# A change to a kernel

A Trainium2 kernel in raw Bass. Each change is traced through the code before it is run; then its result is given, and at the end why.

## The inputs

The reference program's inputs, by name, type and shape:

~~~text
x: float32 [2, 512, 128]
ctx_768: float32 [2, 32, 96]
mask_BxS_bf0: bool [2, 512]
mask_BxS2_bf0: bool [2, 32]
L0_xattn_ln1_w: float32 [128]
L0_xattn_ln1_b: float32 [128]
L0_xattn_qkv_w: float32 [128, 384]
L0_xattn_qkv_b: float32 [384]
L0_xattn_proj_w: float32 [128, 128]
L0_xattn_proj_b: float32 [128]
L0_xattn_ln2_w: float32 [128]
L0_xattn_ln2_b: float32 [128]
L0_xattn_q_w: float32 [128, 128]
L0_xattn_q_b: float32 [128]
L0_xattn_k_w: float32 [96, 128]
L0_xattn_k_b: float32 [128]
L0_xattn_v_w: float32 [96, 128]
L0_xattn_v_b: float32 [128]
L0_xattn_out_w: float32 [128, 128]
L0_xattn_out_b: float32 [128]
L0_xattn_ln3_w: float32 [128]
L0_xattn_ln3_b: float32 [128]
L0_xattn_mlp1_w: float32 [128, 512]
L0_xattn_mlp1_b: float32 [512]
L0_xattn_mlp2_w: float32 [512, 128]
L0_xattn_mlp2_b: float32 [128]
L1_xattn_Wq1: float32 [128, 1024]
L1_xattn_Wk1: float32 [128, 1024]
L1_xattn_Wv1: float32 [128, 1024]
L1_xattn_Wo1: float32 [1024, 128]
L1_xattn_bo1: float32 [128]
L1_xattn_Wq2: float32 [128, 1024]
L1_xattn_Wk2: float32 [96, 1024]
L1_xattn_Wv2: float32 [96, 1024]
L1_xattn_Wo2: float32 [1024, 128]
L1_xattn_bo2: float32 [128]
L1_xattn_Wp: float32 [128, 1024]
L1_xattn_bp: float32 [1024]
L1_xattn_W2: float32 [512, 128]
L1_xattn_b2: float32 [128]
L1_xattn_g1: float32 [128]
L1_xattn_be1: float32 [128]
L1_xattn_g2: float32 [128]
L1_xattn_be2: float32 [128]
L1_xattn_g3: float32 [128]
L1_xattn_be3: float32 [128]
L2_xattn_wq1: float32 [1024, 128]
L2_xattn_wk1: float32 [1024, 128]
L2_xattn_wv1: float32 [1024, 128]
L2_xattn_wo1: float32 [128, 1024]
L2_xattn_bo1: float32 [128]
L2_xattn_wq2: float32 [1024, 128]
L2_xattn_wk2: float32 [1024, 96]
L2_xattn_wv2: float32 [1024, 96]
L2_xattn_wo2: float32 [128, 1024]
L2_xattn_bo2: float32 [128]
L2_xattn_w_geglu: float32 [1024, 128]
L2_xattn_b_geglu: float32 [1024]
L2_xattn_w_ffout: float32 [128, 512]
L2_xattn_b_ffout: float32 [128]
L2_xattn_ln1_g: float32 [128]
L2_xattn_ln1_b: float32 [128]
L2_xattn_ln2_g: float32 [128]
L2_xattn_ln2_b: float32 [128]
L2_xattn_ln3_g: float32 [128]
L2_xattn_ln3_b: float32 [128]
L3_xattn_n1_w: float32 [128]
L3_xattn_n1_b: float32 [128]
L3_xattn_n2_w: float32 [128]
L3_xattn_n2_b: float32 [128]
L3_xattn_n3_w: float32 [128]
L3_xattn_n3_b: float32 [128]
L3_xattn_q1_w: float32 [128, 1024]
L3_xattn_k1_w: float32 [128, 1024]
L3_xattn_v1_w: float32 [128, 1024]
L3_xattn_o1_w: float32 [1024, 128]
L3_xattn_o1_b: float32 [128]
L3_xattn_q2_w: float32 [128, 1024]
L3_xattn_k2_w: float32 [96, 1024]
L3_xattn_v2_w: float32 [96, 1024]
L3_xattn_o2_w: float32 [1024, 128]
L3_xattn_o2_b: float32 [128]
L3_xattn_ff1_w: float32 [128, 1024]
L3_xattn_ff1_b: float32 [1024]
L3_xattn_ff2_w: float32 [512, 128]
L3_xattn_ff2_b: float32 [128]
~~~

## The kernel

This version passes the check below. Parts that the changes do not touch are left out, as marked.

~~~python
import concourse.bass as bass
from concourse import mybir
from contextlib import ExitStack
B, T, C = 2, 512, 128
NT = B * T // 128
TB = T // 128
S, CE = 32, 96
H = 16
D0 = C // H
D = 64
HID = 512
FC = HID // 128
# ... lines 13 to 17 left out
LOOP_LAYERS = 3
HALVES = LOOP_LAYERS * B
# ... lines 20 to 31 left out
class Steps:
    def __init__(self, engine, semaphore):
        self.engine, self.semaphore, self.n = engine, semaphore, 0
    def add(self, instruction):
        instruction.then_inc(self.semaphore, 1)
        self.n += 1
    def wait(self):
        self.engine.wait_ge(self.semaphore, self.n)
# ... lines 40 to 48 left out
def decoder_stack_kernel(nc, x_in, ctx_t, tgt_mask, enc_mask, consts, w0_qk, w0, wk0, vec0, rows0,
# ... lines 50 to 58 left out
    out_dram = out.rearrange("b (t p) c -> p (b t) c", p=128)
    ctx = ExitStack()
    with ctx:
# ... lines 62 to 66 left out
        xhat = sb("xhat", [128, TB, C])
        hT = sb("hT", [128, NT * 128])
# ... lines 69 to 71 left out
        mv = sb("mv", [128, NT, 2])
        veps = sb("veps", [128, NT])
        rstd = sb("rstd", [128, NT])
        shift = sb("shift", [128, NT])
        less = sb("less", [128, NT])
        mhalf = sb("mhalf", [128, NT])
        eps = sb("eps", [128, NT])
        minus = sb("minus", [128, NT])
        cst = sb("cst", [128, 128 + 128 + 4 + H])
        ident, tri = cst[:, 0:128], cst[:, 128:256]
# ... lines 82 to 93 left out
        w_p, w_2 = wf[:, 0:2 * HID], wf[:, 2 * HID:].rearrange("p (j c) -> p j c", j=FC)
# ... lines 95 to 121 left out
        Gm = sb("Gm", [128, B, H * S])
        Um = sb("Um", [128, B, 4, C])
# ... lines 124 to 133 left out
        U4 = late[:, 0:FC * T].rearrange("p (j t) -> p j t", j=FC)
# ... lines 135 to 156 left out
        P2_last = room[:, 0:TB * T].rearrange("p (t j n) -> p t j n", t=TB, j=4)
# ... lines 158 to 163 left out
        pool_pad, dve_pad, act_pad = sb("pool_pad", [128, 1]), sb("dve_pad", [128, 1]), sb("act_pad", [128, 1])
        km8 = sb("km8", [128, NT], u8)
        keep = sb("keep", [128, NT])
        ps = ctx.enter_context(nc.psum_tensor("ps", [128, 8, 512], f32))
# ... lines 168 to 175 left out
        ln_var, ln_rstd, ln_xhat = sem("ln_var"), sem("ln_rstd"), sem("ln_xhat")
        ln_turned, ln_hT, ln_hi, ln_lo = sem("ln_turned"), sem("ln_hT"), sem("ln_hi"), sem("ln_lo")
        bias_added = sem("bias_added")
# ... lines 179 to 200 left out
        op_ready, o_done = sem("op_ready"), sem("o_done")
        kv2_ready, kv2_done = sem("kv2_ready"), sem("kv2_done")
        g_ready, g_done, u_ready, u_done = sem("g_ready"), sem("g_done"), sem("u_ready"), sem("u_done")
        c_ready, c_sub, c_exp, c_rec, c_norm = sem("c_ready"), sem("c_sub"), sem("c_exp"), sem("c_rec"), sem("c_norm")
        ct_ready, ct_done, co_ready, c_added = sem("ct_ready"), sem("ct_done"), sem("co_ready"), sem("c_added")
        f_ready, f_gelu, f_u = sem("f_ready"), sem("f_gelu"), sem("f_u")
        fo_ready, ff_added = sem("fo_ready"), sem("ff_added")
        stored = sem("stored")
        block = ctx.enter_context(nc.Block())
        ATTN, CROSS, FF = range(3)
        S0, M0, X_BANK, O_BANK, F0, F1 = 0, 2, 4, 5, 6, 7
        def layer_of(g):
            return g // B
        def batch_of(g):
            return g % B
        def ln_nth(h, part):
            return B + 3 * (h + B) + (part - 1) % 3 + 1 - (h == HALVES - 1)
        def bias_nth(h, part):
            if h == FIRST and part != ATTN:
                return B + part
            return 3 * h + (13, 8, 9)[part]
        def nth(h, n=1, i=0):
            return (h + B) * n + i + 1
        def w_nth(l, i):
            return 1 if l == 0 else 1 + (l - 1) * PAIRS + i + 1
        def f_nth(h, value, j):
            if h < 0:
                return (h + B) * FC + j + 1
            return B * FC + h * 2 * FC + (j // 2) * 4 + 2 * value + j % 2 + 1
        FIRST = -B
        NEXT_WEIGHTS = ((), (), (), (0, 1), (2, 3), (4, 5), (6, 7), ())
        FIRST_GATE_BANK = (F0, F1, M0, M0 + 1)
        LAST = HALVES - 1
        LAST_GATE, LAST_VALUE = (1, 2, 4, 6), (3, 5, 7, 8)
        LAST_VALUE_BANK = (X_BANK, O_BANK, F1, S0)
        LAST_TURN_BANK = (F1, X_BANK, O_BANK, F1)
        def last_f(n):
            return f_nth(LAST, 0, 0) - 1 + n
        def of_v(l, i):
            return wvo[:, l % 2, i, 0:C]
        def of_out(l, i):
# ... lines 242 to 247 stand in the diff
            return slice((b * TB + t) * 128, (b * TB + t + 1) * 128)
        def cross_bias_row(h):
            return r0[:, 2, :] if h < 0 else rl[:, layer_of(h) % 2, 1, :]
        def ff_bias_row(h):
            return r0[:, 3, :] if h < 0 else rl[:, layer_of(h) % 2, 2, :]
# ... lines 253 to 260 left out
        def maxima_bank(r):
            return (M0, M0 + 1, S0, S0 + 1)[r % 4] if r < ROUNDS0 else M0 + r % 2
# ... lines 263 to 267 left out
        def _(sp):
            sp.dma_start(cst[:, :], consts).then_inc(consts_loaded, 16)
            sp.dma_start(v0[:, :], vec0).then_inc(consts_loaded, 16)
            sp.dma_start(wqk[:, :], w0_qk[0, :, :]).then_inc(wqk_loaded, 16)
            sp.dma_start(wf[:, :], w0).then_inc(w0_loaded, 16)
            sp.dma_start(r0[:, :, :], rows0.partition_broadcast(128)).then_inc(w0_loaded, 16)
            sp.dma_start(ctxT[:, :], ctx_t).then_inc(w0_loaded, 16)
            sp.dma_start(wkv0, wk0).then_inc(w0_loaded, 16)
            def attn_weights(l):
                return w_attn[l, :, :].rearrange("p (i n) -> p i n", i=PAIRS)
            def qk_weights(l):
                sp.dma_start(wraw[:, :, :], attn_weights(l)[:, :, 0:2 * C]).then_inc(wa_loaded, 16)
            def vo_weights(l):
                sp.dma_start(wvo[:, l % 2, :, :], attn_weights(l)[:, :, 2 * C:4 * C]).then_inc(wvo_loaded, 16)
# ... lines 282 to 286 left out
            def vectors(l):
                sp.dma_start(vl[:, l % 2, :], vec[l, :, :]).then_inc(vec_loaded, 16)
                sp.dma_start(rl[:, l % 2, :, :], rows[l, :, :].partition_broadcast(128)).then_inc(vec_loaded, 16)
            def ff_weights(l):
                sp.dma_start(wf[:, :], w_ff[l, :, :]).then_inc(ff_loaded, 16)
            def spread_keys(u):
                sp.wait_ge(k0_done, u + 1)
                sp.wait_ge(zeroed_kz, 1)
                if u >= RING:
                    sp.wait_ge(s0_exp, step0(u - RING + 1, 0))
                for j in range(G0):
                    own = slice(32 * j, 32 * j + 32)
                    sp.dma_start(KZ[own, u % RING, j, :].bitcast(f32), KX0[own, :].bitcast(f32)).then_inc(kz_done, 16)
            def group_weights(u):
                sp.wait_ge(q0_hi, u)
                sp.wait_ge(shift_done, u)
                sp.dma_start(wqk[:, :], w0_qk[group0(u), :, :]).then_inc(wqk_loaded, 16)
# ... lines 304 to 313 left out
            sp.wait_ge(w_lo, w_nth(0, PAIRS - 1))
            qk_weights(1)
            sp.wait_ge(o0_ready, UNITS0)
            vo_weights(0)
            sp.wait_ge(ff_added, B)
            vo_weights(1)
            ff_weights(0)
            sp.wait_ge(u_ready, B + 2)
            cross_weights(1)
            sp.wait_ge(w_lo, w_nth(1, PAIRS - 1))
            qk_weights(2)
            sp.wait_ge(op_ready, nth(1))
            vo_weights(2)
            sp.wait_ge(ff_added, B + 2)
            vectors(2)
            ff_weights(1)
            sp.wait_ge(u_ready, B + 4)
# ... lines 331 to 340 stand in the diff
            pool.memset(ones_r[:, :].bitcast(f32), 1.0).then_inc(ones_written, 1)
            with nc.allow_non_contiguous_dma(reason="a mask of one byte per token, tokens onto partitions"):
                pool.dma_start(km8[:, :], tgt_mask.rearrange("b (t p) -> p (b t)", p=128)).then_inc(masks_loaded, 16)
            pool.dma_start(tm8[:, :, :], tgt_mask.rearrange("(a b) t -> a b t", a=1)).then_inc(masks_loaded, 16)
            pool.dma_start(em8[:, :, :], enc_mask.rearrange("(a b) s -> a b s", a=1)).then_inc(masks_loaded, 16)
            pool.memset(mhalf[:, :], -0.5).then_inc(zeroed, 1)
            pool.memset(eps[:, :], EPS).then_inc(zeroed, 1)
            pool.memset(minus[:, :], -1.0).then_inc(zeroed, 1)
            pool.memset(pool_pad[:, :], 0.0).then_inc(pad_written, 1)
            pool.memset(onehot[:, :], 0.0).then_inc(zeroed, 1)
            pool.memset(sel[:, :], 0.0).then_inc(zeroed, 1)
            for part in mcol0:
                pool.memset(part, 0.0).then_inc(zeroed, 1)
            pool.wait_ge(zeroed, 7)
# ... lines 355 to 369 stand in the diff
                                   row.unsqueeze(1).to_broadcast([128, TB, C]), ALU.add).then_inc(bias_added, 1)
            def shifts(u):
                pool.wait_ge(wqk_loaded, 16 * (u + 1))
                pool.wait_ge(consts_loaded, 32)
                pool.tensor_tensor(qk_shift[:, :], wqk[:, 256:258],
                                   cst[:, 256:260].rearrange("p (n w) -> p n w", w=2)[:, :, 1], ALU.mult)\
                    .then_inc(shift_done, 1)
            def zero_diagonal(u, s):
                pool.wait_ge(s0_exp, step0(u, SCORED0[s]))
                pool.wait_ge(pad_written, u * TB + s + 1)
                pool.tensor_tensor(pool_pad[:, :], mhalf[:, 0:1], mhalf[:, 0:1], ALU.add).then_inc(pad_written, 1)
# ... lines 381 to 383 left out
            def fold_context0():
                yield 3
                pool.wait_ge(kv2_done, 2)
                for b in range(B):
                    for src, dst in ((K2T, Kc), (V2T, Vc)):
                        ins = pool.tensor_tensor(dst[:, b, :].rearrange("p (h s) -> p h s", s=S),
                                                 src[:, b * S:(b + 1) * S].unsqueeze(1).to_broadcast([128, H, S]),
                                                 head_mask.unsqueeze(2).to_broadcast([128, H, S]), ALU.mult)
                    ins.then_inc(blocks_done, 1)
                    yield 6
            def hT_lo(g):
                b = batch_of(g)
                pool.wait_ge(ln_hT, ln_nth(g - B, ATTN))
# ... lines 397 to 403 left out
            def first_weights_lo():
                for i in range(PAIRS):
                    yield 17 + i
                    pool.wait_ge(w_hi, 1)
                    ins = pool.tensor_tensor(Wl[:, i, :], wraw[:, i, :], Wh[:, i, :].bitcast(f32), ALU.subtract)
                ins.then_inc(w_lo, 1)
            def first_tail():
# ... lines 411 to 415 left out
                for t, place in enumerate((7, 8, 10, 11)):
# ... lines 417 to 419 left out
                    pool.tensor_tensor(p, p, crec[:, t % 2, :].unsqueeze(2).to_broadcast([128, H, S]),
                                       ALU.mult).then_inc(c_norm, 1)
# ... lines 422 to 429 left out
            def tail(h):
# ... lines 431 to 436 left out
                bias_of(ln_nth(h, CROSS), b, cross_bias_row(h))
                for t in range(TB):
# ... lines 439 to 441 left out
                    pool.tensor_tensor(p, p, crec[:, t % 2, :].unsqueeze(2).to_broadcast([128, H, S]),
                                       ALU.mult).then_inc(c_norm, 1)
                yield 12.5
                rstd_of(ln_nth(h, FF), b)
                yield 14.5
                bias_of(ln_nth(h, FF), b, ff_bias_row(h))
                yield 17
                pool.wait_ge(vec_loaded, 32 * max(2, layer_of(h - 1) + 2))
                bias_of(ln_nth(h - 1, ATTN), batch_of(h - 1), rl[:, (layer_of(h - 1) + 1) % 2, 0, :])
                if l + 1 < LOOP_LAYERS:
                    yield 20
                    rstd_of(ln_nth(h, ATTN), b)
                    yield 22
# ... lines 455 to 469 stand in the diff
                pool.memset(late[:, 0:4 * T], 0.0).then_inc(zeroed_b, 1)
            def key_sum(c, s):
                pool.wait_ge(s_exp, 4 * c + s + 1)
                if s == 1:
                    if c >= 1:
                        pool.wait_ge(l_ready, c)
                    pool.tensor_tensor(Psum[:, :, :], Pt[:, c % 2, 0, :, :], Pt[:, c % 2, 1, :, :], ALU.add)\
                        .then_inc(p_part if c < COUPLES - 1 else p_sum, 1)
                else:
                    pool.wait_ge(p_part, 2 * c + s - 1)
                    ins = pool.tensor_tensor(Psum[:, :, :], Psum[:, :, :], Pt[:, c % 2, s, :, :], ALU.add)
                    ins.then_inc(p_part if s == 2 else p_sum, 1)
# ... lines 482 to 485 left out
            def normalise(c):
# ... lines 487 to 490 left out
                pool.tensor_tensor(On[:, c % PAIRS, :], Osb, spread[:, :], ALU.mult).then_inc(o_norm, 1)
# ... lines 492 to 545 left out
        def _(act):
            for b in range(B):
                act.dma_start(x[:, rows_of(b), :], x_dram[:, rows_of(b), :]).then_inc(x_loaded[b], 16)
            act.wait_ge(zeroed, 1)
            act.activation(act_pad[:, :], mhalf[:, 0:1], ACT.Exp)
            def normalise_rows(nth_ln, b):
                act.wait_ge(ln_rstd, nth_ln)
                if nth_ln > 1:
                    act.wait_ge(ln_turned, nth_ln - 1)
                for n in range(b * TB, (b + 1) * TB):
                    ins = act.activation(xhat[:, n % TB, :], x[:, n, :], ACT.Identity, bias=shift[:, n:n + 1],
                                         scale=rstd[:, n:n + 1])
                ins.then_inc(ln_xhat, 1)
            def finish_turn(nth_ln, b, bank, scale, bias, split=False):
                act.wait_ge(ln_turned, nth_ln)
                if split:
                    act.activation(hTh[:, cols_of(b)], ps[:, bank, :], ACT.Identity, bias=bias, scale=scale)\
                       .then_inc(ln_hi, 1)
                act.activation(hT[:, cols_of(b)], ps[:, bank, :], ACT.Identity, bias=bias, scale=scale)\
                   .then_inc(ln_hT, 1)
            def k_out0(u):
# ... lines 567 to 571 left out
                act.activation(Xt, ps[:, X_BANK, :], ACT.Identity, bias=qk_shift[:, 1:2], scale=tK).then_inc(k0_hi, 1)
            def q_out0(u):
# ... lines 574 to 576 left out
                act.activation(Xt, ps[:, X_BANK, :], ACT.Identity, bias=qk_shift[:, 0:1], scale=tQ).then_inc(q0_hi, 1)
            def exps0(u, k):
# ... lines 579 to 589 left out
                act.activation(dst, src, ACT.Exp, scale=SCALE0).then_inc(s0_exp, 1)
            def sums_out0(u):
                act.wait_ge(o0_ready, u + 1)
                act.activation(OS, ps[:, O_BANK, :], ACT.Copy).then_inc(o0_copied, 1)
            def early():
# ... lines 595 to 601 left out
                for i in range(0, PAIRS, 2):
                    yield 13 + i // 2
                    act.wait_ge(wa_loaded, 16)
                    ins = act.activation(Wh[:, i:i + 2, :], wraw[:, i:i + 2, :], ACT.Copy)
                ins.then_inc(w_hi, 1)
                for b in range(B):
                    yield 24 + b
                    act.wait_ge(g_ready, b + 1)
                    act.activation(Gm[:, b, :], ps[:, F0, :], ACT.Copy).then_inc(g_done, 1)
# ... lines 611 to 615 left out
            def first_tail():
# ... lines 617 to 624 left out
                def exp(t):
                    act.wait_ge(c_sub, nth(h, TB, t))
                    act.activation(E4[:, t, :], E4[:, t, :], ACT.Exp, scale=SCALE0).then_inc(c_exp, 1)
                def turned(t):
                    act.wait_ge(ct_ready, nth(h, TB, t))
                    if t >= 2:
                        act.wait_ge(co_ready, nth(h, TB, t - 2))
# ... lines 632 to 644 left out
                for j in range(FC):
                    act.wait_ge(f_ready, f_nth(h, 0, j))
                    act.activation(U4[:, j, :], ps[:, FIRST_GATE_BANK[j], :], ACT.Gelu, bias=v0[:, 6 + j:7 + j])\
                       .then_inc(f_gelu, 1)
# ... lines 649 to 653 left out
            def tail(h):
# ... lines 655 to 664 left out
                def exp(t):
                    act.wait_ge(c_sub, nth(h, TB, t))
                    act.activation(E4[:, t, :], E4[:, t, :], ACT.Exp, scale=SCALE0 if l < 0 else SCALE)\
                       .then_inc(c_exp, 1)
                def turned(t):
                    act.wait_ge(ct_ready, nth(h, TB, t))
                    if t >= 2:
                        act.wait_ge(co_ready, nth(h, TB, t - 2))
# ... lines 673 to 688 left out
                def gelu(j):
                    act.wait_ge(f_ready, f_nth(h, 0, j))
                    if l < 0:
                        act.activation(U4[:, j, :], ps[:, F0 + j % 2, :], ACT.Gelu, bias=v[:, 6 + j:7 + j])\
                           .then_inc(f_gelu, 1)
                    else:
                        act.activation(G2[:, j % 2, :], ps[:, F0 + j % 2, :], ACT.Gelu, bias=v[:, 10 + j:11 + j])\
                           .then_inc(f_gelu, 1)
# ... lines 697 to 702 left out
                if l + 1 < LOOP_LAYERS:
                    yield 20
                    normalise_rows(ln_nth(h, ATTN), b)
                    yield 21
                    act.wait_ge(vec_loaded, 32 * max(2, l + 2))
                    after = vl[:, (l + 1) % 2, :]
                    finish_turn(ln_nth(h, ATTN), b, F1, after[:, 0:1], after[:, 1:2], split=True)
# ... lines 710 to 717 stand in the diff
                def turned(t):
                    act.wait_ge(ct_ready, nth(h, TB, t))
                    act.activation(P2_last[:, t, :, :].rearrange("p j t -> p (j t)"), ps[:, LAST_TURN_BANK[t], :],
                                   ACT.Copy).then_inc(ct_done, 1)
                exp(0)
                exp(1)
                exp(2)
                turned(0)
# ... lines 726 to 733 stand in the diff
                       .then_inc(f_gelu, 1)
            def fold_context(l):
                yield 24
                act.wait_ge(zeroed_b, l + 1)
                for n, dst in enumerate((K2b, V2b)):
                    act.wait_ge(kv2_ready, 1 + l * 2 + n + 1)
                    for e in range(2):
                        half = slice(64 * e, 64 * e + 64)
                        ins = act.activation(
                            dst[half, :, :, e * S:(e + 1) * S].rearrange("p j b s -> p (j b) s"),
                            ps[half, F0 + n, :].rearrange("p (k s) -> p k s", s=S), ACT.Copy)
                    ins.then_inc(kv2_done, 1)
                yield 26
                for r in range(2):
                    act.wait_ge(g_ready, B + l * 2 + r + 1)
                    for b in range(B):
                        src = ps[:, F0 + r, :].rearrange("p (j b n) -> p j b n", b=B, n=2 * S)[:, :, b, :]
                        half = Gm[:, b, r * 256:(r + 1) * 256].rearrange("p (j n) -> p j n", n=2 * S)
                        ins = act.activation(half, src, ACT.Copy)
                    ins.then_inc(g_done, 1)
# ... lines 754 to 761 left out
            def k_out(c):
# ... lines 763 to 766 left out
                act.activation(QK[:, c % RING, KHI, :], ps[:, X_BANK, :], ACT.Copy).then_inc(k_hi, 1)
# ... lines 768 to 770 left out
            def q_out(c):
                act.wait_ge(q_ready, c + 1)
                act.activation(QK[:, c % RING, QHI, :], ps[:, X_BANK, :], ACT.Copy).then_inc(q_hi, 1)
# ... lines 774 to 777 left out
            def exps(c, s):
# ... lines 779 to 781 left out
                act.activation(Pt[:, c % 2, s, :, :], ps[:, S0:S0 + 2, :], ACT.Exp, scale=SCALE).then_inc(s_exp, 1)
            def sums_out(c):
# ... lines 784 to 786 left out
                act.activation(Osb, ps[:, O_BANK, :], ACT.Copy).then_inc(o_copied, 1)
# ... lines 788 to 822 left out
            for g in range(HALVES):
                l, b = layer_of(g), batch_of(g)
                fill = ahead if g == 0 else Filler(tail(g - 1), *([fold_context(l)] if b == 0 else []))
                for i in range(PAIRS):
# ... lines 827 to 845 left out
                    if b == 1 and l + 1 < LOOP_LAYERS:
                        for pair in NEXT_WEIGHTS[i]:
                            weights_hi(l + 1, pair)
                fill.rest()
            sums_out(COUPLES - 1)
            last_tail()
        @block.vector
# ... lines 853 to 865 stand in the diff
                dve.wait_ge(k0_hi, u + 1)
                if u >= 1:
                    dve.wait_ge(kz_done, 64 * u)
                dve.scalar_tensor_tensor(out=KX0, in0=XH.bitcast(f32), scalar=sK, in1=Xt,
                                         op0=ALU.mult, op1=ALU.add).then_inc(k0_done, 1)
            def q_part(u):
                dve.wait_ge(q0_hi, u + 1)
                dve.scalar_tensor_tensor(out=QX0[u % 2], in0=XH.bitcast(f32), scalar=sQ, in1=Xt,
                                         op0=ALU.mult, op1=ALU.add).then_inc(q0_done, 1)
            mcol0_heads = [part.rearrange("p t (j r) -> p t j r", r=32) for part in mcol0]
# ... lines 876 to 882 left out
            def build_maxima0(u):
                dve.wait_ge(m0_ready, u + 1)
                dve.wait_ge(q0_done, u + 1)
                dve.tensor_tensor(QM[:, u % 2, :], ps[:, X_BANK, :], QX0[u % 2].bitcast(f32), ALU.add)\
                   .then_inc(m0_done, 1)
            def outputs0(u):
# ... lines 889 to 892 left out
                steps.wait()
                cols = slice(group0(u) * G0 * D0, (group0(u) + 1) * G0 * D0)
                for t in range(TB):
                    ins = dve.tensor_tensor(O0[:, batch0(u) * TB + t, cols].rearrange("p (j d) -> p j d", d=D0),
                                            o[:, t, :, 0:D0], r[:, t, :].unsqueeze(2).to_broadcast([128, G0, D0]),
                                            ALU.mult)
                ins.then_inc(o0_done, 1)
            def values0(b):
# ... lines 901 to 903 left out
                for t in range(TB):
                    ins = dve.tensor_tensor(Vpad[:, b * TB + t, :, 0:D0],
# ... lines 906 to 908 left out
                steps.wait()
                for t in range(TB):
# ... lines 911 to 913 left out
                    ins = dve.tensor_tensor(Vpad[:, n, :, D0], keep[:, n:n + 1].to_broadcast([128, H]),
                                            keep[:, n:n + 1].to_broadcast([128, H]), ALU.mult)
                ins.then_inc(v0_done, 1)
            def early():
# ... lines 918 to 922 left out
                steps.wait()
                steps.add(dve.tensor_reduce(poison[:, 0:B], keepn[:, :, :], X, ALU.add))
                steps.wait()
                steps.add(dve.reciprocal(poison[:, B:2 * B], poison[:, 0:B]))
                steps.wait()
                steps.add(dve.tensor_scalar(poison[:, 2 * B:3 * B], poison[:, B:2 * B], 0.0, None, ALU.mult))
                for b in range(B):
# ... lines 930 to 934 left out
                    steps.wait()
                    dve.tensor_scalar(cross_bias[:, b, :], cross_bias[:, b, :], poison[:, 2 * B + b:2 * B + b + 1],
                                      None, ALU.add).then_inc(cross_bias_done, 1)
            def first_tail():
                h, b = FIRST, batch_of(FIRST)
                def add_rows():
                    return dve.tensor_tensor(x[:, rows_of(b), :], ps[:, F0, :].rearrange("p (t c) -> p t c", c=C),
                                             x[:, rows_of(b), :], ALU.add)
                yield 1
                dve.wait_ge(op_ready, nth(h))
                dve.wait_ge(bias_added, b + 1)
                add_rows().then_inc(o_done, 1)
                ln_stats(b, o_done, nth(h))
                def centre(t):
                    dve.wait_ge(c_ready, nth(h, TB, t))
                    sc = ps[:, F0 + t % 2, :].rearrange("p (h s) -> p h s", s=S)
                    steps.add(dve.tensor_reduce(cmax[:, t % 2, :], sc, X, ALU.max))
                    steps.wait()
                    dve.tensor_tensor(E4[:, t, :].rearrange("p (h s) -> p h s", s=S), sc,
                                      cmax[:, t % 2, :].unsqueeze(2).to_broadcast([128, H, S]),
                                      ALU.subtract).then_inc(c_sub, 1)
                def sums(t):
# ... lines 957 to 959 left out
                    steps.wait()
# ... lines 961 to 978 left out
                dve.wait_ge(co_ready, nth(h, TB, TB - 1))
                dve.wait_ge(bias_added, bias_nth(h, CROSS))
                add_rows().then_inc(c_added, 1)
                ln_stats(b, c_added, nth(h))
                yield 18
                dve.wait_ge(fo_ready, nth(h))
                dve.wait_ge(bias_added, bias_nth(h, FF))
                add_rows().then_inc(ff_added, 1)
                ln_stats(b, ff_added, nth(h))
            def tail(h):
                l, b = layer_of(h), batch_of(h)
                def add_rows():
                    return dve.tensor_tensor(x[:, rows_of(b), :], ps[:, F0, :].rearrange("p (t c) -> p t c", c=C),
                                             x[:, rows_of(b), :], ALU.add)
                yield 2
                dve.wait_ge(op_ready, nth(h))
                dve.wait_ge(bias_added, b + 1 if l < 0 else bias_nth(h - B, ATTN))
                add_rows().then_inc(o_done, 1)
                ln_stats(b, o_done, nth(h))
                def centre(t):
                    dve.wait_ge(c_ready, nth(h, TB, t))
                    sc = ps[:, F0 + t % 2, :].rearrange("p (h s) -> p h s", s=S)
                    steps.add(dve.tensor_reduce(cmax[:, t % 2, :], sc, X, ALU.max))
                    steps.wait()
                    dve.tensor_tensor(E4[:, t, :].rearrange("p (h s) -> p h s", s=S), sc,
                                      cmax[:, t % 2, :].unsqueeze(2).to_broadcast([128, H, S]),
                                      ALU.subtract).then_inc(c_sub, 1)
                def sums(t):
# ... lines 1007 to 1009 left out
                    steps.wait()
# ... lines 1011 to 1027 left out
                dve.wait_ge(co_ready, nth(h, TB, TB - 1))
                dve.wait_ge(bias_added, bias_nth(h, CROSS))
                add_rows().then_inc(c_added, 1)
                ln_stats(b, c_added, nth(h))
                def gated(j):
                    dve.wait_ge(f_gelu, nth(h, FC, j))
                    dve.wait_ge(f_ready, f_nth(h, 1, j))
                    dve.scalar_tensor_tensor(out=U4[:, j, :], in0=ps[:, F0 + j % 2, :],
                                             scalar=vl[:, l % 2, 6 + j:7 + j], in1=G2[:, j % 2, :],
                                             op0=ALU.add, op1=ALU.mult).then_inc(f_u, 1)
# ... lines 1038 to 1045 left out
                dve.wait_ge(fo_ready, nth(h))
                dve.wait_ge(bias_added, bias_nth(h, FF))
                add_rows().then_inc(ff_added, 1)
                if l + 1 < LOOP_LAYERS:
                    ln_stats(b, ff_added, nth(h))
            def last_sums():
                c = COUPLES - 1
                dve.wait_ge(s_exp, 4 * c + 4)
                dve.wait_ge(fo_ready, nth(LAST - 1))
                dve.tensor_tensor(Psum_last, Pt[:, c % 2, 2, :, :], Pt[:, c % 2, 3, :, :], ALU.add)\
                   .then_inc(p_late, 1)
            def last_normalise():
                c = COUPLES - 1
                dve.wait_ge(o_copied, c + 1)
                dve.wait_ge(l_spread, c + 1)
                dve.wait_ge(o_norm, c)
# ... lines 1062 to 1074 stand in the diff
                    steps.add(dve.tensor_reduce(cmax[:, t % 2, :], sc, X, ALU.max))
                    steps.wait()
                    dve.tensor_tensor(E4[:, t, :].rearrange("p (h s) -> p h s", s=S), sc,
                                      cmax[:, t % 2, :].unsqueeze(2).to_broadcast([128, H, S]),
                                      ALU.subtract).then_inc(c_sub, 1)
                def sums(t):
                    dve.wait_ge(c_exp, nth(h, TB, t))
                    steps.add(dve.tensor_reduce(csum[:, t % 2, :], E4[:, t, :].rearrange("p (h s) -> p h s", s=S),
                                                X, ALU.add))
                    steps.wait()
# ... lines 1085 to 1087 left out
                centre(0)
                centre(1)
                sums(0)
                centre(2)
                sums(1)
# ... lines 1093 to 1111 stand in the diff
                                  QK[:, c % RING, KHI, 0:128].bitcast(f32), ALU.subtract)
                dve.tensor_tensor(K_step[:, c % 2, :], ps[:, X_BANK, 128:T], K_step[:, c % 2, :], ALU.subtract).then_inc(k_cut, 1)
            def q_rest(c):
                dve.wait_ge(q_hi, c + 1)
                dve.tensor_tensor(QK[:, c % RING, QLO, :], ps[:, X_BANK, :], QK[:, c % RING, QHI, :].bitcast(f32),
                                  ALU.subtract).then_inc(q_lo, 1)
            def maxima(c, t):
                dve.wait_ge(d_ready, 4 * c + t + 1)
                dve.tensor_reduce(mcol[:, :, t], ps[:, M0:M0 + 2, :], X, ALU.max, negate=True).then_inc(d_max, 1)
            def build_maxima(c):
                dve.wait_ge(m_ready, c + 1)
                dve.tensor_tensor(QM[0:D + TB, c % 2, :].rearrange("p (t q) -> p t q", t=TB),
                                  ps[0:D + TB, M0, 0:128].unsqueeze(1).to_broadcast([D + TB, TB, 128]),
                                  sel[0:D + TB, :].unsqueeze(2).to_broadcast([D + TB, TB, 128]), ALU.mult)\
                   .then_inc(m_built, 1)
            def inverse_sums(c):
                dve.wait_ge(l_ready, c + 1)
                dve.transpose(Lt[:, 0:T // 2], ps[:, X_BANK, 0:T // 2]).then_inc(l_turned, 1)
# ... lines 1130 to 1149 left out
            dve.tensor_scalar(tmr[:, :, :], tm8[:, :, :], -BIG, None, ALU.mult).then_inc(masks_done, 1)
            steps.add(dve.tensor_scalar(keep[:, :], km8[:, :], -1.0, 1.0, ALU.mult, ALU.add))
            dve.tensor_copy(ident_bf[:, :], ident).then_inc(bf_done, 1)
# ... lines 1153 to 1168 left out
            for e in range(2):
                own = slice(64 * e, 64 * e + TB)
                dve.tensor_copy(sel[own, :], ident[own, own]).then_inc(sel_done, 1)
# ... lines 1172 to 1238 left out
        def _(pe):
            def idle_ones(bank, count):
                for _ in range(count):
                    pe.matmul(ps[:, bank, :].rearrange("p (n r) -> p n r", n=TB), ones_r[:, :],
                              ones_r[:, :].unsqueeze(1).to_broadcast([128, TB, 128]), start=True, stop=True)
            def turn_rows(nth_ln, b, bank):
                pe.wait_ge(ln_xhat, nth_ln)
                for t in range(TB):
                    mm = pe.transpose(ps[:, bank, t * 128:(t + 1) * 128], xhat[:, t, :], ident)
                mm.then_inc(ln_turned, 1)
# ... lines 1249 to 1261 left out
            def row_max0(r):
# ... lines 1263 to 1269 left out
                w, bank = (t + 1) * 128, maxima_bank(r)
# ... lines 1271 to 1286 left out
            def scores0(u, k):
# ... lines 1288 to 1292 left out
                for m, j in enumerate(heads):
                    bank, at = S0 + m // per_bank, m % per_bank * n
# ... lines 1295 to 1423 left out
            def tail(h):
# ... lines 1425 to 1474 left out
                def scores_of(t):
                    if t == 0:
                        pe.wait_ge(ln_hT, ln_nth(h, CROSS))
                        pe.wait_ge(o_done, nth(h))
                    if t >= 2:
                        pe.wait_ge(c_sub, nth(h, TB, t - 2))
# ... lines 1481 to 1484 left out
                    mm.then_inc(c_ready, 1)
                def turn(t):
                    pe.wait_ge(c_norm, nth(h, TB, t))
                    if t == 0:
                        pe.wait_ge(c_sub, nth(h, TB, TB - 1))
# ... lines 1490 to 1494 left out
                def outs(t):
# ... lines 1496 to 1499 left out
                    mm.then_inc(co_ready, 1)
# ... lines 1501 to 1517 left out
                def gate(j):
                    w = w0_m1[:, j * 128:(j + 1) * 128] if l < 0 else w_p[:, HID + j * 128:HID + (j + 1) * 128]
                    pe.matmul(ps[:, F0 + j % 2, :], w, hT[:, cols_of(b)], start=True, stop=True).then_inc(f_ready, 1)
                def value(j):
                    pe.wait_ge(f_gelu, nth(h, FC, j))
                    pe.matmul(ps[:, F0 + j % 2, :], w_p[:, j * 128:(j + 1) * 128], hT[:, cols_of(b)],
                              start=True, stop=True).then_inc(f_ready, 1)
# ... lines 1525 to 1527 left out
                pe.wait_ge(c_added, nth(h))
                pe.wait_ge(ln_hT, ln_nth(h, FF))
# ... lines 1530 to 1536 left out
                for j in range(2, FC):
                    if l >= 0:
                        pe.wait_ge(f_u, FC * h + j - 1)
                    else:
                        pe.wait_ge(f_gelu, nth(h, FC, j - 2))
# ... lines 1542 to 1547 left out
                if l >= 0:
                    pe.wait_ge(f_u, FC * (h + 1))
                else:
                    pe.wait_ge(f_gelu, nth(h, FC, FC - 1))
# ... lines 1552 to 1556 left out
                mm.then_inc(fo_ready, 1)
# ... lines 1558 to 1560 left out
            def last_rows():
                h, l = LAST, layer_of(LAST)
                def out_rows(t, pairs):
                    for i in pairs:
                        mm = pe.matmul(ps[:, F0, t * C:(t + 1) * C], On[:, i, t * 128:(t + 1) * 128], of_out(l, i),
                                       start=t == 0 and i == 0, stop=i == PAIRS - 1, skip_group_check=True)
                    return mm
                for place, first, end in ((22, 0, 2), (24, 2, 4), (28, 4, 6)):
                    yield place
                    pe.wait_ge(o_norm, h * PAIRS + end)
                    if first == 0:
                        pe.wait_ge(u_done, B + 2 * l + 2)
                        pe.wait_ge(ff_added, nth(h - 1))
# ... lines 1574 to 1577 left out
                for t in range(TB):
                    out_rows(t, (PAIRS - 2,))
                yield 41
                pe.wait_ge(o_norm, (h + 1) * PAIRS)
                for t in range(TB):
                    mm = out_rows(t, (PAIRS - 1,))
# ... lines 1584 to 1595 stand in the diff
                        pe.wait_ge(ct_done, nth(h, TB, 0))
                    for j in range(4):
                        mm = pe.transpose(ps[:, LAST_TURN_BANK[t], j * 128:(j + 1) * 128],
                                          E4[:, t, j * 128:(j + 1) * 128], ident)
                    mm.then_inc(ct_ready, 1)
                def outs(t):
# ... lines 1602 to 1609 stand in the diff
                for t in range(1, TB):
# ... lines 1611 to 1642 stand in the diff
                pe.wait_ge(ff_added, nth(2 * l - 1))
                pe.wait_ge(ln_hT, ln_nth(2 * l - 1, ATTN))
                pe.wait_ge(ln_hi, nth(2 * l - 1))
                for n in range(2):
                    for j in range(PAIRS):
                        mm = pe.matmul(ps[:, F0 + n, j * B * S:(j + 1) * B * S], wc[:, n, j * 128:(j + 1) * 128],
# ... lines 1649 to 1652 left out
                for r in range(2):
                    for j in range(4 * r, 4 * r + 4):
                        mm = pe.matmul(ps[:, F0 + r, (j % 4) * 128:(j % 4 + 1) * 128], wx[:, j, 0:C],
# ... lines 1656 to 1658 left out
                for b in range(B):
                    pe.wait_ge(g_done, B + 2 * l + b + 1)
                    for j in range(PAIRS):
                        mm = pe.matmul(ps[64 * (j % 2):64 * (j % 2) + 64, F0 + b, (j // 2) * C:(j // 2 + 1) * C],
# ... lines 1663 to 1713 left out
            def scores(c, s):
# ... lines 1715 to 1730 left out
                if s == 0:
                    for e in range(2):
                        own = slice(D * e, D * e + D)
                        mm = pe.matmul(ps[:, S0 + e, :], ones_r[own, :], QM[own, c % 2, :], start=False, stop=True,
                                       skip_group_check=True)
# ... lines 1736 to 1979 left out
~~~

## The check

Each version is built for the chip and then run in the instruction-level simulator with its race detector on. The run must end, and the outputs must be finite and agree with the reference within bounds. A version can fail by a data race, a semaphore race, a deadlock, NaN or inf, wrong values, a read of memory that it has not written, or a refusal by the build. The simulator fills memory that was never written with NaN and refuses most reads of bytes that still belong to an earlier tile. The race detector takes semaphore waits and drains, with what follows from them, as order. Queue order serves between TensorE's matmuls and transposes, except in the row-tile case below; on another engine it does not order a compute instruction's write after an earlier compute instruction's read, whatever the distance. It also counts as data races, when nothing orders them, two engines on one PSUM bank and 32-partition quadrant, reads included; two matmuls from different row tiles of one tiling mode into one bank and quadrant; and two Pool instructions in which different Q7 cores both read or both write the same 16 partitions, the cores being counted from each operand's start partition. A wait on an engine's compute instruction covers its earlier compute instructions. Most reads of SBUF or PSUM bytes last written under another tensor's name are refused, padding included.

## Change 1, to the kernel above

~~~diff
--- before.py
+++ after.py
@@ -242,6 +242,15 @@
             return wvo[:, l % 2, i, C:2 * C]
         def rows_of(b):
             return slice(b * TB, (b + 1) * TB)
+        def half_rows(k):
+            return slice(batch_of(LAST) * TB + 2 * k, batch_of(LAST) * TB + 2 * k + 2)
+        def half_cols(k):
+            return slice(half_rows(k).start * 128, half_rows(k).stop * 128)
+        def turn_bank(part, k):
+            return F1 if k == 0 else X_BANK if part == CROSS else O_BANK
+        OUT_BANK, DOWN_BANK = (F0, S0), (F0, S0 + 1)
+        def half_ln(part, k):
+            return ln_nth(LAST, CROSS) + 2 * (part == FF) + k
         def cols_of(b):
             return slice(b * T, (b + 1) * T)
         def tokens_of(b, t):
@@ -331,10 +340,10 @@
             cross_weights(2)
             sp.wait_ge(ff_added, B + 4)
             ff_weights(2)
-            for b in range(B):
-                sp.wait_ge(ff_added, LOOP_LAYERS * B + b + 1)
-                sp.dma_start(out_dram[:, rows_of(b), :], x[:, rows_of(b), :]).then_inc(stored, 16)
-            sp.wait_ge(stored, 16 * B)
+            for n, done in enumerate((rows_of(0), half_rows(0), half_rows(1))):
+                sp.wait_ge(ff_added, nth(LAST - 1) + n)
+                sp.dma_start(out_dram[:, done, :], x[:, done, :]).then_inc(stored, 16)
+            sp.wait_ge(stored, 16 * 3)
         @block.gpsimd
         def _(pool):
             steps = Steps(pool, pool_step)
@@ -355,15 +364,17 @@
             pool.memset(onehot[:, :].rearrange("p (j r) -> p j r", r=32)[:, :, ROW_MASK:ROW_MASK + 1], 1.0)\
                 .then_inc(setup_done, 1)
             pool.memset(Vpad[:, 0:TB, :, :], 0.0).then_inc(zeroed_v, 1)
+            def rstd_rows(nth_ln, done):
+                pool.wait_ge(ln_var, nth_ln)
+                steps.add(pool.tensor_tensor(veps[:, done], mv[:, done, 1], eps[:, done], ALU.add))
+                steps.add(pool.tensor_tensor(less[:, done], mv[:, done, 0], minus[:, done], ALU.mult))
+                steps.wait()
+                steps.add(pool.tensor_tensor(rstd[:, done], veps[:, done], mhalf[:, done], ALU.pow))
+                steps.wait()
+                pool.tensor_tensor(shift[:, done], less[:, done], rstd[:, done], ALU.mult)\
+                    .then_inc(ln_rstd, 1)
             def rstd_of(nth_ln, b):
-                pool.wait_ge(ln_var, nth_ln)
-                steps.add(pool.tensor_tensor(veps[:, rows_of(b)], mv[:, rows_of(b), 1], eps[:, rows_of(b)], ALU.add))
-                steps.add(pool.tensor_tensor(less[:, rows_of(b)], mv[:, rows_of(b), 0], minus[:, rows_of(b)], ALU.mult))
-                steps.wait()
-                steps.add(pool.tensor_tensor(rstd[:, rows_of(b)], veps[:, rows_of(b)], mhalf[:, rows_of(b)], ALU.pow))
-                steps.wait()
-                pool.tensor_tensor(shift[:, rows_of(b)], less[:, rows_of(b)], rstd[:, rows_of(b)], ALU.mult)\
-                    .then_inc(ln_rstd, 1)
+                rstd_rows(nth_ln, rows_of(b))
             def bias_of(nth_ln, b, row):
                 pool.wait_ge(ln_xhat, nth_ln)
                 pool.tensor_tensor(x[:, rows_of(b), :], x[:, rows_of(b), :],
@@ -455,15 +466,17 @@
                     hT_lo(h + B)
             def last_tail():
                 h, b = LAST, batch_of(LAST)
-                rstd_of(ln_nth(h, CROSS), b)
-                bias_of(ln_nth(h, CROSS), b, cross_bias_row(h))
+                rstd_rows(half_ln(CROSS, 0), half_rows(0))
+                rstd_rows(half_ln(CROSS, 1), half_rows(1))
+                bias_of(half_ln(CROSS, 1), b, cross_bias_row(h))
                 for t in range(TB):
                     pool.wait_ge(c_rec, nth(h, TB, t))
                     p = E4[:, t, :].rearrange("p (h s) -> p h s", s=S)
                     pool.tensor_tensor(p, p, crec[:, t % 2, :].unsqueeze(2).to_broadcast([128, H, S]),
                                        ALU.mult).then_inc(c_norm, 1)
-                rstd_of(ln_nth(h, FF), b)
-                bias_of(ln_nth(h, FF), b, ff_bias_row(h))
+                rstd_rows(half_ln(FF, 0), half_rows(0))
+                rstd_rows(half_ln(FF, 1), half_rows(1))
+                bias_of(half_ln(FF, 1), b, ff_bias_row(h))
             def zero_blocks(l):
                 yield 20
                 pool.wait_ge(fo_ready, nth(2 * l - 1))
@@ -710,8 +723,21 @@
             def last_tail():
                 h, l, b = LAST, layer_of(LAST), batch_of(LAST)
                 v = vl[:, l % 2, :]
-                normalise_rows(ln_nth(h, CROSS), b)
-                finish_turn(ln_nth(h, CROSS), b, F1, v[:, 2:3], v[:, 3:4])
+                def normalise_half(part, k):
+                    act.wait_ge(ln_rstd, half_ln(part, k))
+                    act.wait_ge(ln_turned, max(half_ln(CROSS, 0) - 1, half_ln(part, k) - 2))
+                    for n in range(half_rows(k).start, half_rows(k).stop):
+                        ins = act.activation(xhat[:, n % TB, :], x[:, n, :], ACT.Identity, bias=shift[:, n:n + 1],
+                                             scale=rstd[:, n:n + 1])
+                    ins.then_inc(ln_xhat, 1)
+                def finish_half(part, k, scale, bias):
+                    act.wait_ge(ln_turned, half_ln(part, k))
+                    act.activation(hT[:, half_cols(k)], ps[:, turn_bank(part, k), 256 * k:256 * k + 256], ACT.Identity, bias=bias,
+                                   scale=scale).then_inc(ln_hT, 1)
+                normalise_half(CROSS, 0)
+                finish_half(CROSS, 0, v[:, 2:3], v[:, 3:4])
+                normalise_half(CROSS, 1)
+                finish_half(CROSS, 1, v[:, 2:3], v[:, 3:4])
                 def exp(t):
                     act.wait_ge(c_sub, nth(h, TB, t))
                     act.activation(E4[:, t, :], E4[:, t, :], ACT.Exp, scale=SCALE).then_inc(c_exp, 1)
@@ -726,8 +752,10 @@
                 exp(3)
                 for t in range(1, TB):
                     turned(t)
-                normalise_rows(ln_nth(h, FF), b)
-                finish_turn(ln_nth(h, FF), b, F1, v[:, 4:5], v[:, 5:6])
+                normalise_half(FF, 0)
+                finish_half(FF, 0, v[:, 4:5], v[:, 5:6])
+                normalise_half(FF, 1)
+                finish_half(FF, 1, v[:, 4:5], v[:, 5:6])
                 for j in range(FC):
                     act.wait_ge(f_ready, last_f(LAST_GATE[j]))
                     act.activation(G_last[:, j, :], ps[:, S0 + j, :], ACT.Gelu, bias=v[:, 10 + j:11 + j])\
@@ -853,13 +881,15 @@
         def _(dve):
             steps = Steps(dve, dve_step)
             def ln_stats(b, x_ready, x_nth):
+                stats_of(rows_of(b), x_ready, x_nth)
+            def stats_of(done, x_ready, x_nth):
                 dve.wait_ge(x_ready, x_nth)
-                for n in range(b * TB, (b + 1) * TB):
+                for n in range(done.start, done.stop):
                     ins = dve.bn_stats(stats[:, n, :], x[:, n, :])
                 steps.add(ins)
                 steps.wait()
                 dve.memset(dve_pad[:, :], 0.0)
-                for n in range(b * TB, (b + 1) * TB):
+                for n in range(done.start, done.stop):
                     ins = dve.bn_aggr(mv[:, n, :], stats[:, n, :])
                 ins.then_inc(ln_var, 1)
             def k_part(u):
@@ -1062,13 +1092,17 @@
                 dve.tensor_tensor(On[:, c % PAIRS, :], Osb, spread[:, :], ALU.mult).then_inc(o_norm, 1)
             def last_tail():
                 h, l, b = LAST, layer_of(LAST), batch_of(LAST)
-                def add_rows():
-                    return dve.tensor_tensor(x[:, rows_of(b), :], ps[:, F0, :].rearrange("p (t c) -> p t c", c=C),
-                                             x[:, rows_of(b), :], ALU.add)
+                def add_half(k, bank):
+                    done = half_rows(k)
+                    return dve.tensor_tensor(x[:, done, :],
+                                             ps[:, bank, 256 * k:256 * k + 256].rearrange("p (t c) -> p t c", c=C),
+                                             x[:, done, :], ALU.add)
+                dve.wait_ge(bias_added, bias_nth(h - B, ATTN))
                 dve.wait_ge(op_ready, nth(h))
-                dve.wait_ge(bias_added, bias_nth(h - B, ATTN))
-                add_rows().then_inc(o_done, 1)
-                ln_stats(b, o_done, nth(h))
+                dve.tensor_tensor(x[:, rows_of(b), :], ps[:, F0, :].rearrange("p (t c) -> p t c", c=C),
+                                  x[:, rows_of(b), :], ALU.add).then_inc(o_done, 1)
+                for k in range(2):
+                    stats_of(half_rows(k), o_done, nth(h))
                 def centre(t):
                     dve.wait_ge(c_ready, nth(h, TB, t))
                     sc = ps[:, S0 + t, :].rearrange("p (h s) -> p h s", s=S)
@@ -1093,19 +1127,21 @@
                 centre(3)
                 sums(2)
                 sums(3)
-                dve.wait_ge(co_ready, nth(h, TB, TB - 1))
                 dve.wait_ge(bias_added, bias_nth(h, CROSS))
-                add_rows().then_inc(c_added, 1)
-                ln_stats(b, c_added, nth(h))
+                for k in range(2):
+                    dve.wait_ge(co_ready, nth(h, TB, 2 * k + 1))
+                    add_half(k, OUT_BANK[k]).then_inc(c_added, 1)
+                    stats_of(half_rows(k), c_added, nth(h) + k)
                 for j in range(FC):
                     dve.wait_ge(f_gelu, nth(h, FC, j))
                     dve.wait_ge(f_ready, last_f(LAST_VALUE[j]))
                     dve.scalar_tensor_tensor(out=U4[:, j, :], in0=ps[:, LAST_VALUE_BANK[j], :],
                                              scalar=vl[:, l % 2, 6 + j:7 + j], in1=G_last[:, j, :],
                                              op0=ALU.add, op1=ALU.mult).then_inc(f_u, 1)
-                dve.wait_ge(fo_ready, nth(h))
                 dve.wait_ge(bias_added, bias_nth(h, FF))
-                add_rows().then_inc(ff_added, 1)
+                for k in range(2):
+                    dve.wait_ge(fo_ready, nth(h) + k)
+                    add_half(k, DOWN_BANK[k]).then_inc(ff_added, 1)
             def k_rest(c):
                 dve.wait_ge(k_hi, c + 1)
                 dve.tensor_tensor(QK[:, c % RING, KLO, 0:128], ps[:, X_BANK, 0:128],
@@ -1584,12 +1620,18 @@
                 mm.then_inc(op_ready, 1)
             def last_tail():
                 h, l, b = LAST, layer_of(LAST), batch_of(LAST)
-                idle_ones(S0, 22)
-                turn_rows(ln_nth(h, CROSS), b, F1)
-                pe.wait_ge(ln_hT, ln_nth(h, CROSS))
-                for t in range(TB):
-                    pe.matmul(ps[:, S0 + t, :], hT[:, tokens_of(b, t)], Gm[:, b, :], start=True, stop=True)\
-                      .then_inc(c_ready, 1)
+                def turn_half(part, k):
+                    pe.wait_ge(ln_xhat, half_ln(part, k))
+                    for t in (2 * k, 2 * k + 1):
+                        mm = pe.transpose(ps[:, turn_bank(part, k), t * 128:(t + 1) * 128], xhat[:, t, :], ident)
+                    mm.then_inc(ln_turned, 1)
+                idle_ones(S0, 14)
+                for k in range(2):
+                    turn_half(CROSS, k)
+                    pe.wait_ge(ln_hT, half_ln(CROSS, k))
+                    for t in (2 * k, 2 * k + 1):
+                        pe.matmul(ps[:, S0 + t, :], hT[:, tokens_of(b, t)], Gm[:, b, :], start=True, stop=True)\
+                          .then_inc(c_ready, 1)
                 def turn(t):
                     pe.wait_ge(c_norm, nth(h, TB, t))
                     if t == 3:
@@ -1602,8 +1644,10 @@
                     pe.wait_ge(ct_done, nth(h, TB, t))
                     if t == 0:
                         pe.wait_ge(o_done, nth(h))
+                    if t == 2:
+                        pe.wait_ge(c_sub, nth(h, TB, 0))
                     for j in range(4):
-                        mm = pe.matmul(ps[:, F0, t * C:(t + 1) * C], P2_last[:, t, j, :], Um[:, b, j, :],
+                        mm = pe.matmul(ps[:, OUT_BANK[t // 2], t * C:(t + 1) * C], P2_last[:, t, j, :], Um[:, b, j, :],
                                        start=j == 0, stop=j == 3)
                     mm.then_inc(co_ready, 1)
                 turn(0)
@@ -1611,32 +1655,40 @@
                     turn(t)
                     outs(t - 1)
                 outs(TB - 1)
-                idle_ones(S0, 22)
-                turn_rows(ln_nth(h, FF), b, F1)
-                pe.wait_ge(ln_hT, ln_nth(h, FF))
-                def gate(j):
-                    pe.matmul(ps[:, S0 + j, :], w_p[:, HID + j * 128:HID + (j + 1) * 128], hT[:, cols_of(b)],
-                              start=True, stop=True).then_inc(f_ready, 1)
-                def value(j):
-                    if LAST_VALUE_BANK[j] == S0:
-                        pe.wait_ge(f_gelu, nth(h, FC, 0))
-                    pe.matmul(ps[:, LAST_VALUE_BANK[j], :], w_p[:, j * 128:(j + 1) * 128], hT[:, cols_of(b)],
-                              start=True, stop=True).then_inc(f_ready, 1)
-                gate(0)
-                gate(1)
-                value(0)
-                gate(2)
-                value(1)
-                gate(3)
-                value(2)
-                value(3)
-                pe.wait_ge(c_added, nth(h))
+                def gate(j, k):
+                    return pe.matmul(ps[:, S0 + j, 256 * k:256 * k + 256], w_p[:, HID + j * 128:HID + (j + 1) * 128],
+                                     hT[:, half_cols(k)], start=True, stop=True)
+                def value(j, k):
+                    return pe.matmul(ps[:, LAST_VALUE_BANK[j], 256 * k:256 * k + 256], w_p[:, j * 128:(j + 1) * 128],
+                                     hT[:, half_cols(k)], start=True, stop=True)
+                idle_ones(M0 + 1, 12)
+                turn_half(FF, 0)
+                pe.wait_ge(ln_hT, half_ln(FF, 0))
+                pe.wait_ge(c_added, nth(h) + 1)
+                for j in range(FC):
+                    gate(j, 0)
+                turn_half(FF, 1)
+                value(0, 0)
+                pe.wait_ge(ln_hT, half_ln(FF, 1))
+                gate(0, 1).then_inc(f_ready, 1)
+                gate(1, 1).then_inc(f_ready, 1)
+                value(0, 1).then_inc(f_ready, 1)
+                gate(2, 1).then_inc(f_ready, 1)
+                value(1, 0)
+                value(1, 1).then_inc(f_ready, 1)
+                gate(3, 1).then_inc(f_ready, 1)
+                value(2, 0)
+                value(2, 1).then_inc(f_ready, 1)
+                pe.wait_ge(f_gelu, nth(h, FC, 0))
+                value(3, 0)
+                value(3, 1).then_inc(f_ready, 1)
                 for j in range(FC):
                     pe.wait_ge(f_u, FC * h + j + 1)
                     for t in range(TB):
-                        mm = pe.matmul(ps[:, F0, t * C:(t + 1) * C], U4[:, j, t * 128:(t + 1) * 128], w_2[:, j, :],
-                                       start=j == 0 and t == 0, stop=j == FC - 1, skip_group_check=True)
-                mm.then_inc(fo_ready, 1)
+                        mm = pe.matmul(ps[:, DOWN_BANK[t // 2], t * C:(t + 1) * C], U4[:, j, t * 128:(t + 1) * 128], w_2[:, j, :],
+                                       start=j == 0 and t % 2 == 0, stop=j == FC - 1, skip_group_check=True)
+                        if j == FC - 1 and t % 2 == 1:
+                            mm.then_inc(fo_ready, 1)
             def fold_context(l):
                 yield 24
                 pe.wait_ge(cross_loaded, 32 * (l + 1))
~~~

### Trace

1. The diff, hunk by hunk.
- Helpers: `half_rows`, `half_cols`, `turn_bank`, `OUT_BANK`, `DOWN_BANK` and `half_ln`.
- Sync stores: three stores, gated by `ff_added`; final `stored` wait of 48.
- Pool: `rstd_rows` is `rstd_of` over a slice; the last tail calls it per half, with one full-batch `bias_of` per part.
- ACT last tail: normalise and finish per half, touching `xhat`, `hT`, banks F1, X_BANK, O_BANK.
- DVE: `stats_of` over a slice; residual adds per half from banks (F0, S0) and (F0, S0+1).
- PE last tail: turns, gates and values per half, the `idle_ones` counts and one bank changed, outputs and down projection split over two banks.

2. Counts of the layer norm. LAST is 5, B is 2. `ln_nth(5, CROSS)` = 2 + 21 + 0 + 1 - 1 = 23. `half_ln` gives 23, 24 for CROSS and 25, 26 for FF. DVE increments `ln_var` once per `stats_of`, Pool `ln_rstd` once per `rstd_rows`, ACT `ln_xhat` and `ln_hT` once per half, PE `ln_turned` once per half. All five sequences run 23 to 26. The tail of h=4 ends at `ln_nth(4, FF)` = 22, so nothing overlaps.

3. Reuse of `xhat`. Half 0 owns slots 0 and 1, half 1 slots 2 and 3. The `ln_turned` waits are 22, 22, 23, 24. FF half 0 overwrites slots 0 and 1 after turn 23, their last reader; FF half 1 does so after 24. This closes.

4. Does `bias_of(half_ln(CROSS, 1), ...)` rewrite x rows 4 to 7 too early? It waits for `ln_xhat` 24. That increment is ACT's, after both halves were read, and follows `ln_rstd` 24 and `ln_var` 24, hence both `bn_stats` passes. For FF the chain is the same with 26. `bias_added` still gains one per part, so `bias_nth` 23 and 24 hold.

5. `stats_of` twice in a row: `dve_pad` is written twice. The second memset follows `steps.wait()` on a later `bn_stats`, which covers the first memset. The `stats` and `mv` rows are disjoint.

6. Stores. `nth(4)` = 7, so the waits are 7, 8, 9. DVE raises `ff_added` to 7 for h=4, to 8 after half 0 and 9 after half 1. The row ranges 0:4, 4:6, 6:8 are disjoint. Three DMAs give 48.

7. CROSS turns. Half 0 goes to F1 columns 0:256, half 1 to X_BANK columns 256:512, and ACT reads those columns. X_BANK was last used by the final couple. DVE's `last_normalise` waits for `l_spread` and stands after that couple's inverse sums, and PE waits `o_norm` at (h+1)*PAIRS before `last_tail`. The lines producing `l_spread` are left out. PE takes `ln_hT` 24 before `turn(1)` reuses X_BANK.

8. Scores: `c_ready` gets 29 to 32 in order of t, matching `nth(5, 4, t)`. Each t has its own bank 0 to 3, and `hT` columns are split by half.

9. Outputs. t=0,1 use F0; t=2,3 use S0, whose scores DVE reads in `centre(0)`. The new line `pe.wait_ge(c_sub, nth(h, TB, 0))` covers that. DVE adds half 0 at `co_ready` 30 from F0 while PE is in S0; half 1 waits for 32. `start=j == 0` clears the bank's bits, but each t's group is finished before the next starts, and the Trainium skill's PSUM page says the data stay.

10. `idle_ones(M0 + 1, 12)` writes bank 3, which `centre(3)` reads. PE's `turn(3)` waited for `c_norm` 32, which follows `c_rec`, `c_exp` and `c_sub` of t=3. The bank is free.

11. FF turns and gates. F1 was read by ACT's `turned(3)`, covered by `ct_done` in `outs(3)`. O_BANK was read by `turned(2)`, likewise covered. Gates into S0 need DVE's add of half 1 done: `pe.wait_ge(c_added, nth(h) + 1)` = 9 gives it. No cycle: DVE reaches 9 from `co_ready` 32, already issued by PE. Value 0 goes to X_BANK, free by then; value 1 to O_BANK and value 2 to F1, after `ln_hT` 26.

12. `f_ready` order: gate0 1, gate1 2, value0 3, gate2 4, value1 5, gate3 6, value2 7, value3 8. This equals LAST_GATE (1,2,4,6) and LAST_VALUE (3,5,7,8). The increment sits on the half 1 matmul, and matmuls complete in order. Value 3 reuses S0 after `f_gelu` 29, which is gelu 0 done.

13. Down projection. `DOWN_BANK` = (F0, S0+1) = banks 6 and 1. F0 was last read by the half 0 cross add, `c_added` 8, covered by 9. Who reads bank 1 last? Gate 1 was written there, and ACT reads it: `act.activation(G_last[:, j, :], ps[:, S0 + j, :], ACT.Gelu, ...)` with j=1, raising `f_gelu` to 30.

14. Which wait puts PE behind `f_gelu` 30? PE waits `f_gelu` 29 before value 3, then `pe.wait_ge(f_u, FC * h + j + 1)`, which is 21 for j=0. DVE raises `f_u` to 21 after its j=0 instruction, whose waits are `f_gelu` 29 and `f_ready` 3. Its wait for `f_gelu` 30 comes only at j=1, giving `f_u` 22. Five earlier loop tails give `f_u` 20, so 21 is indeed j=0.

15. At j=0 PE issues t=0,1 into F0, then t=2 and t=3 into bank 1 with only `f_u` 21 behind it; t=2 has `start` true. ACT's gelu of j=1 reads all 512 columns of bank 1 on all partitions. No wait orders that read before the write. The `c_added` and `ln_hT` waits precede the gates, so they cannot cover it. The old code accumulated into F0 only, and had no such hazard. Both a plain overwrite of gate 1's columns 256:512 and a two-engine access to one bank and quadrant follow.

16. Does S0+1 clash elsewhere? DVE reads bank 1 for the final half 1 add after `fo_ready` 9, PE's last matmul. Half 0 reads F0 at `fo_ready` 8, raised at t=1 of j=3, with PE only in bank 1 after that. Those are fine, and the two accumulation groups lie in separate banks with one `start` each.

17. Forecast: no deadlock or count error appears ahead of the down projection. The first fault is the write of bank S0+1 by the j=0, t=2 matmul, unordered with ACT's gelu of gate 1. It does not depend on timing for a detector that goes by semaphores. Wrong values are possible only on a schedule where the write lands early, so they rank behind the data race.

Verdict before the run: it fails with a data race (chance of passing: 4 in 100).

### Result

The version failed with a data race.

~~~text
PsumBankConflict: PSUM bank conflict (core 0): PE WRITE(ps) and the earlier Activation READ(ps) both use PSUM bank 1, partitions 0-31, and nothing orders them: the earlier instruction is Activation instruction #852 and engine PE is only synchronized with Activation instructions through #851.
Prior Instruction I-3197 : ACT Activation wait:S[f_ready]>=50 out=[dt.float32@room_set+2560:[[16384, 128], [1, 512]]] in=[dt.float32@ps_set+512:[[4096, 128], [1, 512]], dt.float32@vl_set+11:[[28, 128], [1, 1]], 1, 0] func=ActivationFunctionType.Gelu  update:S[f_gelu]++1
Current Instruction I-12191 :  PE Matmult out=[dt.float32@ps_set+768:[[4096, 128], [1, 128]]] in=[dt.float32@wf_set+1024:[[1536, 128], [1, 128]], dt.float32@late_set+256:[[3072, 128], [1, 128]]] start_tensor_calc=True stop_tensor_calc=False tile_size=(128, 128) tile_position=(0, 0) 
~~~

## Trying a fix

Step 15 found this fault. Activation #852 is the gelu of j=1, which waits for `f_ready` 50 and raises `f_gelu` to 30. I-12191, at `ps_set+768`, is the down projection's j=0, t=2 matmul in bank 1, with PE covered only through #851, `f_gelu` 29.

~~~diff
--- before.py
+++ after.py
@@ -1686,4 +1686,6 @@
                     pe.wait_ge(f_u, FC * h + j + 1)
                     for t in range(TB):
+                        if j == 0 and t == 2:
+                            pe.wait_ge(f_gelu, nth(h, FC, 1))
                         mm = pe.matmul(ps[:, DOWN_BANK[t // 2], t * C:(t + 1) * C], U4[:, j, t * 128:(t + 1) * 128], w_2[:, j, :],
                                        start=j == 0 and t % 2 == 0, stop=j == FC - 1, skip_group_check=True)
~~~

`nth(h, FC, 1)` is 30, so the first write of bank 1 now follows the last read of gate 1. The gelu of j=1 needs only `f_ready` from matmuls PE has already issued, so no cycle forms. No semaphore count or space changes. The later DVE read of bank 1 waits for `fo_ready` 9, and the bank has one `start`. A second fault in left-out lines is the remaining risk. Chance of passing: 91 in 100.

The patched version passed the check.

The pass confirms that ordering t=2 of j=0 behind `f_gelu` 30 removes the conflict, and that no second fault showed; the patched version was not run on a chip. The patch cures the fault. It gives up only the overlap of gelu 1 with the j=0 products of t=2 and t=3; those of t=0 and t=1 still go ahead into F0. The same wait before the `t` loop at j=0 would also do.

## Why change 1 failed

The deciding rule is that two engines on one PSUM bank and quadrant need an order, which the check states. The Trainium skill's PSUM page says that a TensorE write and a ScalarE read there at once raise `PSUM_COLLISION` and can return wrong data. A chip is exposed when they overlap, and also when the write lands first, since the gelu would then read down-projection products in place of gate 1's values. The version was not run on a chip. Before the change the last tail's down projection accumulated in F0 alone, so it never touched a bank of that tail's gates.

The trace in hindsight. The trace's forecast was right, and steps 13 and 15 decided it. Step 14 has one false number: "whose waits are `f_gelu` 29 and `f_ready` 3". There 3 is the argument of `last_f`, and the wait is 48 + 3 = 51. The finding does not depend on it. Step 7 rested partly on left-out lines for `l_spread`; the patched version's pass shows no fault there in the simulator. No second fault was named beyond wrong values from the same overwrite, which the added wait removes.

To carry over. When an accumulation is split so that part of it moves to another PSUM bank, list the last access to that bank by each other engine, and check that the first write is ordered after all of them, not merely after the reader of a neighbouring bank.
